# A change to a kernel

A Trainium2 kernel in raw Bass. Each change is traced through the code before it is run; then its result is given, and at the end why.

## The inputs

From the reference program:

~~~python
kernel_name = 'mk_gnn_ffn_d1_gnn_r32_d356f4'
~~~

The reference program's inputs, by name, type and shape:

~~~text
x: float32 [10000, 512]
src: int32 [10000]
dst: int32 [10000]
L0_gnn_W_self: float32 [3, 512, 512]
L0_gnn_W_neigh: float32 [3, 512, 512]
L0_gnn_b: float32 [3, 512]
L0_ffn_Wg: float32 [512, 8]
L0_ffn_W1: float32 [8, 512, 64]
L0_ffn_b1: float32 [8, 64]
L0_ffn_W2: float32 [8, 64, 512]
L0_ffn_b2: float32 [8, 512]
L0_ffn_ln_g: float32 [512]
L0_ffn_ln_b: float32 [512]
L0_ffn_out_g: float32 [512]
L0_ffn_out_b: float32 [512]
~~~

## The kernel

This version passes the check below. Parts that the changes do not touch are left out, as marked.

~~~python
from contextlib import ExitStack
import concourse.bass as bass
from concourse import mybir
ALU = mybir.AluOpType
ACT = mybir.ActivationFunctionType
AX = mybir.AxisListType
F32 = mybir.dt.float32
F16 = mybir.dt.float16
BF16 = mybir.dt.bfloat16
I32 = mybir.dt.int32
U32 = mybir.dt.uint32
P = 128
N = 10000
E = 10000
D = 512
KC = D // P
LAYERS = 3
EXPERTS = 8
HIDDEN = 64
EPT = P - 1
T = -(-E // EPT)
TN = -(-N // P)
NLAST = N - (TN - 1) * P
NP_, NF = 80, N // 80
SLOTS = T * P
N_FIRST = 2
STEP_GATE = 26
STEP_INFO = 16
STEP_SLOTS = 20
STEP_SCATTER = 48
STEP_TABLES = 71
def WSTEP(m):
    return 2 + 4 * (m - N_FIRST)
# ... lines 34 to 36 left out
CARRY = 2.0 ** 14
WUP = 2.0 ** 12
LN_UP = 2.0 ** 10
H_UP = 2.0 ** 14
FF_UP = 2.0 ** 5
# ... lines 42 to 49 stand in the diff
    def __init__(self, t, run=0):
        self.t, self.run = t, run
    def __add__(self, n):
        return Tile(self.t + n, self.run)
    @property
# ... lines 55 to 59 left out
    def slot(self, ring):
        return self.t % ring
    @property
    def group(self):
        return self.t // GROUP
    @property
    def place(self):
        return self.t % GROUP
# ... lines 68 to 76 stand in the diff
            if 0 <= step + off < tiles:
                f(Tile(step + off, run))
def run_tiles(tiles, stages, run=0):
    offs = [o for o, _ in stages]
    run_steps(tiles, stages, -max(max(offs), 0), tiles - min(min(offs), 0), run)
# ... lines 82 to 86 left out
        for at, f, arg in jobs:
# ... lines 88 to 90 left out
def after(eng, sem, n):
    if n > 0:
        eng.wait_ge(sem, n)
# ... lines 94 to 109 left out
        self.ylo = sem("p0_ylo")
        self.sp = sem("p0_own")
# ... lines 112 to 126 left out
        self.rr = sem("relu")
# ... lines 128 to 132 left out
        self.tr = sem("turned")
# ... lines 134 to 136 left out
        self.ylo = sem("ylo")
        self.sp = sem("own")
        self.sev = sem("self")
class FfnSems:
    def __init__(self, sem):
        self.out = [sem(f"f3_out{i}") for i in range(2)]
        self.x2 = sem("f3_x2")
# ... lines 144 to 150 left out
        self.xn = sem("f3_xn")
        self.xhi = sem("f3_xhi")
        self.xlo = sem("f3_xlo")
        self.tx = sem("f3_tx")
        self.txc = sem("f3_txc")
        self.gate = sem("f3_gate")
# ... lines 157 to 162 left out
        self.w48 = sem("f3_w48")
        self.pad = sem("f3_pad")
        self.wt = sem("f3_wt")
        self.wtt = sem("f3_wtt")
        self.up = sem("f3_up")
        self.gel = sem("f3_gel")
        self.spread = sem("f3_spread")
        self.hs = sem("f3_hs")
        self.fhi = sem("f3_fhi")
        self.flo = sem("f3_flo")
        self.down = sem("f3_down")
        self.bnz = sem("f3_bnz")
        self.aggz = sem("f3_aggz")
        self.zv = sem("f3_zv")
# ... lines 177 to 180 left out
def build(nc, x, src, dst, W_self, W_neigh, b, Wg, W1, b1, W2, b2, ln_g, ln_b, out_g, out_b, out):
    with ExitStack() as ctx:
        def sb(name, shape, dt=F32):
            return ctx.enter_context(nc.sbuf_tensor(name, shape, dt))
        def ps(name, shape, dt=F32):
            return ctx.enter_context(nc.psum_tensor(name, shape, dt))
        def sem(name):
            return ctx.enter_context(nc.semaphore(name))
        def dram(name, shape, dt):
            return nc.dram_tensor(name, shape, dt)
# ... lines 191 to 196 stand in the diff
        WT = {n: sb(f"w_{n}", [P, 2, KC, D], F16) for n in NAMES}
        wg16 = sb("wg16", [P, KC, 2 * EXPERTS], F16)
        b2s = sb("b2s", [P, D], F16)
        spread = sb("spread", [P, D], F16)
        iden_up = sb("iden_up", [P, P], F16)
        raw = sb("raw", [P, 2, KC, D])
        sq = sb("sq", [P, KC, D])
        ups = sb("ups", [P, 16])
        downs = sb("downs", [P, 16])
        nrm = sb("nrm", [P, 16])
        cmax = sb("cmax", [P, 16])
        bias = sb("bias", [P, LAYERS, D])
        b1b = sb("b1b", [P, D])
# ... lines 210 to 226 left out
        iden = sb("iden", [P, P])
        iden16 = sb("iden16", [P, P], F16)
# ... lines 229 to 257 left out
        HH = [sb(f"HH{i}", [P, 2, D], F16) for i in range(2)]
        HT = [sb(f"HT{i}", [P, 2, KC, P], F16) for i in range(2)]
        YB = [sb(f"YB{i}", [P, 2 * D], F16) for i in range(2)]
        SB = [sb(f"SB{i}", [P, D]) for i in range(2)]
        ss = sb("ss", [P, 2])
        ssm = sb("ssm", [P, 2])
        scl = sb("scl", [P, 2])
# ... lines 265 to 273 stand in the diff
        psS = [ps(f"psS{i}", [P, D]) for i in range(2)]
        s_const = sem("s_const")
# ... lines 276 to 291 left out
        s_wgain = sem("s_wgain")
# ... lines 293 to 297 left out
        s_sc = [sem(f"s_scat{i}") for i in range(2)]
        s_nload = sem("s_nload")
# ... lines 300 to 305 stand in the diff
            return v if dt is F32 else v.bitcast(dt)
# ... lines 307 to 332 left out
        C = {n: i for i, n in enumerate(NAMES)}
        CG, CB = 8, 9
        FINAL = 10
        ctx.enter_context(nc.allow_non_contiguous_dma(reason="the layernorm's gain and bias, as columns"))
# ... lines 337 to 339 left out
        f3 = FfnSems(sem)
# ... lines 341 to 358 stand in the diff
            late_at[0] = at + n
            v = late[0:parts, at:at + n]
            return v if dt is F32 else v.bitcast(dt)
        mvb = lt(4 * GROUP).rearrange("p (i t two) -> p i t two", i=2, two=2)
        vvb = lt(4 * GROUP).rearrange("p (i t two) -> p i t two", i=2, two=2)
        pwb = lt(4 * GROUP).rearrange("p (i t two) -> p i t two", i=2, two=2)
        nbb = lt(2 * GROUP).rearrange("p (i t) -> p i t", i=2)
        r2b = lt(4 * GROUP).rearrange("p (i t) -> p i t", i=4)
        ezb = lt(4 * GROUP).rearrange("p (i t) -> p i t", i=4)
        lgb = lt(2 * GROUP * EXPERTS).rearrange("p (i t e) -> p i t e", i=2, t=GROUP)
        gvb = lt(2 * GROUP * 8).rearrange("p (i t e) -> p i t e", i=2, t=GROUP)
        gib = lt(2 * GROUP * 8, U32).rearrange("p (i t e) -> p i t e", i=2, t=GROUP)
        gapb = lt(2 * GROUP).rearrange("p (i t) -> p i t", i=2)
        thb = lt(2 * GROUP).rearrange("p (i t) -> p i t", i=2)
        hotb = lt(4 * GROUP * EXPERTS).rearrange("p (i t k e) -> p i t k e", i=2, t=GROUP, k=2)
# ... lines 374 to 381 stand in the diff
        st6b = sb("st6b", [P, 6])
        psX = psT[0]
        psWT = psT[1].rearrange("p a c n -> p (a c n)")
        psG = psA[1]
        psH = psY[0]
        psW = psY[1]
        psO = psS
        def products(eng, acc, lhs, w, stop=True):
            n = 0
            for c in range(KC):
                for a, bpart in ((0, 0), (0, 1), (1, 0)):
                    mm = eng.matmul(acc, lhs[:, a, c, :], w[:, bpart, c, :], start=(n == 0),
                                    stop=(stop and n == 3 * KC - 1))
                    n += 1
            return mm
        @block.sync
        def _(sp):
# ... lines 399 to 409 left out
            for l in range(LAYERS):
                sp.dma_start(bias[:, l, :], b[l, :].partition_broadcast(P)).then_inc(s_bload, 16)
            sp.dma_start(b1b[:, :], b1.rearrange("e h -> (e h)").partition_broadcast(P)).then_inc(s_bload, 16)
# ... lines 413 to 415 left out
            for i in range(6):
                sp.dma_start(b2r[EXPERTS * i:EXPERTS * (i + 1), :], b2[:, :]).then_inc(s_bload, 16)
            def load_weight(m):
# ... lines 419 to 442 left out
            def store(t):
                rows = P if not (t.t == TN - 1) else NLAST
                sp.wait_ge(s.yhi, (t + 1).n)
                sp.wait_ge(s.ylo, (t + 1).n)
# ... lines 447 to 454 stand in the diff
                q = ph[l - 1]
# ... lines 456 to 461 left out
                def store_self(t, s=s, l=l):
                    sp.wait_ge(s.sev, (t + 1).n)
                    sp.dma_start(Sd[l][bass.ds(t.t * P, P), :], SB[t.slot(2)][:, :]).then_inc(s.s2[t.slot(2)], 16)
# ... lines 465 to 480 left out
        def _(pool):
# ... lines 482 to 486 left out
            def link(ins):
                n[0] += 1
                ins.then_inc(s_pl, 1)
                pool.wait_ge(s_pl, n[0])
# ... lines 491 to 552 left out
            for l in (1, 2, 3):
# ... lines 554 to 560 left out
                def gather(t, s=s, l=l):
# ... lines 562 to 566 left out
                def by_node(t, s=s, l=l):
# ... lines 568 to 583 left out
                def put_y(t, s=s, l=l):
                    i = t.slot(2)
                    pool.wait_ge(s.yhi, (t + 1).n)
                    pool.wait_ge(s.ylo, (t + 1).n)
# ... lines 588 to 596 left out
            def pow_of_group(t):
# ... lines 598 to 606 left out
            def norm3(t):
# ... lines 608 to 614 left out
            def zr_of(t):
                t = t.own
                i = t.slot(2)
                pool.wait_ge(f3.aggz, (t + 1).n)
                after(pool, f3.o, (t + -1).n)
                pool.tensor_scalar(zv[:, i:i + 1], zm[:, i, 1:2], ezb[:, t.group % 4, t.place:t.place + 1], None, ALU.add
                                   ).then_inc(f3.zv, 1)
                pool.wait_ge(f3.zv, (t + 1).n)
                pool.tensor_tensor(zr[:, i:i + 1], zv[:, i:i + 1], halfpow[:, 1:2], ALU.pow).then_inc(f3.zr, 1)
            def put_out(t):
# ... lines 625 to 629 left out
                        pool.wait_ge(f3.prior[k], 16 * ((TN + 1 - k) // 2))
# ... lines 631 to 638 stand in the diff
        def _(act):
            act.wait_ge(s_bload, 16 * 15)
            def squares(m):
                name = NAMES[m]
                act.wait_ge(s_wload[m % 2], 64 * (m // 2 + 1))
                if name == "w1":
                    act.wait_ge(s_wgain, 1)
                after(act, s_cn, m)
                act.activation(sqw, raw[:, m % 2, :, :], ACT.Square).then_inc(s_sq, 1)
                if name == "w2":
                    act.activation(sqb2[:, :], b2r[0:EXPERTS, :], ACT.Square).then_inc(s_sqb, 1)
# ... lines 650 to 653 left out
            def gate_squares():
                act.wait_ge(s_wgain, 2)
# ... lines 656 to 662 left out
            def hi0(t):
# ... lines 664 to 666 left out
                act.activation(HH[i][:, 0, :], R[i][:, :], ACT.Copy, scale=LN_UP).then_inc(s.hhi, 1)
# ... lines 668 to 679 left out
            def carry_hi(t, l):
                s = ph[l]
                i, nxt = t.slot(2), t + 1
                if t.t == T - 1:
                    return
                act.wait_ge(s.agg, (t + 1).n)
                o = nxt.slot(GRING)
                act.wait_ge(s.g[o], nxt.landed(GRING))
                act.activation(G[o][0:1, 0:D], psA[0 if l == 3 else i][0:1, :], ACT.Copy, scale=1.0 / CARRY
                               ).then_inc(s.chi, 1)
            def relu(t, l):
                s = ph[l]
                i = t.slot(2)
                act.wait_ge(s.r, (t + 1).n)
                if l < 3:
                    after(act, s.hlo, (t + -1).n)
                else:
                    after(act, f3.x2, (t.own + -1).n)
                act.activation(RR[i][:, :], R[i][:, :], ACT.Relu).then_inc(s.rr, 1)
            def hhi(t, l):
# ... lines 700 to 704 left out
                act.activation(HH[i][:, 0, :], RR[i][:, :], ACT.Copy, scale=scl[:, i:i + 1]).then_inc(s.hhi, 1)
            def first_carry(l):
                act.wait_ge(ph[l].g[0], Tile(0, l - 1).landed(GRING))
                act.activation(G[0][0:1, :], G[0][0:1, :], ACT.Copy, scale=0.0).then_inc(ph[l].c0, 1)
# ... lines 709 to 713 left out
            def carry_rest_in(t):
# ... lines 715 to 720 left out
            def sum_squares3(t):
# ... lines 722 to 725 left out
            def xn(t):
                t = t.own
                i, g = t.slot(2), t.group % 2
                act.wait_ge(f3.nb, t.group + 1)
                after(act, f3.xlo, (t + -1).n)
                act.activation(XN[i], X2[t.slot(X2_RING)], ACT.Identity, bias=nbb[:, g, t.place:t.place + 1],
                               scale=pwb[:, g, t.place, 0:1]).then_inc(f3.xn, 1)
            def xhi(t):
                t = t.own
                i = t.slot(2)
                act.wait_ge(f3.xn, (t + 1).n)
                after(act, f3.tx, (t + -1).n)
# ... lines 738 to 746 stand in the diff
                    return
                g, k = t.group, t.place + 1
                act.wait_ge(f3.gap, g + 1)
                after(act, f3.w48, g - 1)
# ... lines 751 to 776 stand in the diff
            def link(ins):
                n[0] += 1
                ins.then_inc(s_dv, 1)
                dve.wait_ge(s_dv, n[0])
# ... lines 781 to 804 left out
                return dve.tensor_scalar(ups[:, c:c + 1], ups[:, c:c + 1], WUP, W2_MOST if c == C["w2"] else None,
                                         ALU.mult, *([ALU.min] if c == C["w2"] else []))
# ... lines 807 to 855 left out
            def weight_lo(m):
                dve.wait_ge(s_scale, m + 1)
                dve.wait_ge(s_whi, m + 1)
                parts = WT[NAMES[m]]
                dve.scalar_tensor_tensor(parts[:, 1, :, :].rearrange("p c n -> p (c n)"),
                                         raw[:, m % 2, :, :].rearrange("p c n -> p (c n)"), ups[:, m:m + 1],
                                         parts[:, 0, :, :].rearrange("p c n -> p (c n)"),
                                         ALU.mult, ALU.subtract).then_inc(s_wlo, 1)
            def gain():
# ... lines 865 to 872 left out
                dve.tensor_scalar(small[:, 0:1], ones[:, 0:1], 1.0, None, ALU.mult).then_inc(s_wgain, 1)
            def gate_gain():
                for c in range(KC):
                    link(dve.tensor_scalar(wgs[:, c, :], wgr[:, c, :], gcol[:, c:c + 1], None, ALU.mult))
                dve.tensor_scalar(small[:, 0:1], ones[:, 0:1], 1.0, None, ALU.mult).then_inc(s_wgain, 1)
# ... lines 878 to 881 left out
            def gate_parts():
                link(scales(CG, 9))
                link(dve.tensor_scalar(wg16[:, :, 0:EXPERTS], wgs[:, :, :], ups[:, CG:CG + 1], None, ALU.mult))
                link(dve.scalar_tensor_tensor(wg16[:, :, EXPERTS:2 * EXPERTS], wgs[:, :, :], ups[:, CG:CG + 1],
                                              wg16[:, :, 0:EXPERTS], ALU.mult, ALU.subtract))
                c1 = C["w1"]
                link(dve.tensor_scalar(small[:, 3:4], nrm[:, c1:c1 + 1], ROOT_D, small[:, 2:3], ALU.mult, ALU.add))
                link(dve.tensor_scalar(small[:, 3:4], small[:, 3:4], 1.0, None, ALU.max))
                link(dve.tensor_scalar(expo[:, :], small[:, 3:4].bitcast(U32), 0x7F800000, None, ALU.bitwise_and))
# ... lines 891 to 907 stand in the diff
                link(dve.tensor_scalar(downs[:, CB:CB + 1], ups[:, CB:CB + 1], 1.0 / CONF_UP, None, ALU.mult))
                link(dve.tensor_scalar(small[:, 7:8], ups[:, CB:CB + 1], ups[:, c2:c2 + 1], None, ALU.mult))
                link(dve.tensor_scalar(iden_up[:, :], iden[:, :], small[:, 7:8], 1.0 / LN_UP, ALU.mult, ALU.mult))
                link(dve.tensor_scalar(ups[:, at], small[:, 7:8], 1.0 / CONF_UP, None, ALU.mult))
                link(dve.tensor_scalar(downs[:, at], small[:, 7:8], small[:, 7:8], 4.0 * LN_EPS / CONF_UP ** 2,
# ... lines 913 to 918 left out
            def bias2_parts():
                rows = 6 * EXPERTS
                at = slice(FINAL, FINAL + 1)
# ... lines 922 to 972 left out
            def ylo(t, l):
# ... lines 974 to 1003 left out
            def free_slots(t):
                for c in range(5):
                    at = bass.ds((t + -STEP_SLOTS).t * 5 + c, 1)
# ... lines 1007 to 1036 left out
            run_plan(TN,
                     [(2, norm0), (0, lambda t: ylo(t, 0)), (1, lambda t: turn(t, 0)), (3, stats0),
                      (0, lambda t: sev(t, 0))],
                     [(WSTEP(m) + 2, weight_norm, m) for m in rest] + [(WSTEP(m) + 3, weight_scale, m) for m in rest]
                     + [(WSTEP(m) + 4, weight_lo, m) for m in rest]
# ... lines 1042 to 1048 stand in the diff
                        (STEP_SCATTER - 1, slots_turned, None), (STEP_TABLES, slot_table_loaded, None),
                        (STEP_TABLES + 2, tables, None)],
# ... lines 1051 to 1057 left out
            def carry_lo(t, l):
# ... lines 1059 to 1063 left out
                dve.scalar_tensor_tensor(G[o][0:1, D:2 * D], psA[0 if l == 3 else i][0:1, :], 1.0 / CARRY,
                                         G[o][0:1, 0:D], ALU.mult, ALU.subtract).then_inc(s.clo, 1)
            def combine(t, l):
                s = ph[l]
                i = t.slot(2)
                if l == 1:
                    dve.wait_ge(s.x[i], t.landed(2))
                else:
                    dve.wait_ge(s.xs[i], Tile(t.t, l - 2).landed(2))
                dve.wait_ge(s.agg, (t + 1).n)
                if l == 3 and not (t.t == T - 1):
                    dve.wait_ge(s.chi, (t + 1).n - t.run)
                after(dve, s.rr, (t + -1).n)
                dve.scalar_tensor_tensor(R[i][:, :], psA[0 if l == 3 else i][:, :], invs[:, l - 1, t.t:t.t + 1],
                                         Sl[i][:, :], ALU.mult, ALU.add).then_inc(s.r, 1)
# ... lines 1079 to 1084 left out
            def sum_floor(t, l):
# ... lines 1086 to 1089 left out
                up = 1.0 if l == 3 else H_UP ** -2
                dve.tensor_scalar(ssm[:, i:i + 1], ss[:, i:i + 1], 1e-24, up, ALU.max, ALU.mult).then_inc(s.ss, 1)
            def hlo(t, l):
# ... lines 1093 to 1095 left out
                dve.scalar_tensor_tensor(HH[i][:, 1, :], RR[i][:, :], scl[:, i:i + 1], HH[i][:, 0, :],
                                         ALU.mult, ALU.subtract).then_inc(s.hlo, 1)
            for l in (1, 2):
                run_tiles(T, [(5, lambda t, l=l: one_hot(t, l)), (2, lambda t, l=l: hlo(t, l)), (0, lambda t, l=l: ylo(t, l)),
                                      (1, lambda t, l=l: turn(t, l)), (3, lambda t, l=l: carry_lo(t, l)),
# ... lines 1101 to 1107 stand in the diff
                dve.wait_ge(s.rr, (t + 1).n)
                t = t.own
                dve.wait_ge(s.xg[i], t.landed(2))
                after(dve, f3.o, (t + (1 - X2_RING)).n)
                dve.scalar_tensor_tensor(X2[q], RR[i][:, :], scl[:, i:i + 1], X[i][:, :], ALU.mult, ALU.add
                                         ).then_inc(f3.x2, 1)
            def x2_stats(t):
                t = t.own
                dve.wait_ge(f3.x2, (t + 1).n)
                dve.bn_stats(st6[:, :], X2[t.slot(X2_RING)]).then_inc(f3.bnx, 1)
            def x2_mean_var(t):
                t = t.own
                dve.wait_ge(f3.bnx, (t + 1).n)
                dve.bn_aggr(mvb[:, t.group % 2, t.place, :], st6[:, :]).then_inc(f3.aggx, 1)
            def group_vars(t):
# ... lines 1123 to 1129 left out
                dve.tensor_scalar(vvb[:, i, 0:k, 0], mvb[:, i, 0:k, 1], (1.0 + LN_EPS) / LN_UP ** 2, (LN_EPS / LN_UP) ** 2,
                                  ALU.mult, ALU.add)
                dve.tensor_scalar(vvb[:, i, 0:k, 1], mvb[:, i, 0:k, 1], LN_EPS, None, ALU.add).then_inc(f3.lnv, 1)
            def group_scales(t):
                t = t.own
                if not t.ends_group:
                    return
# ... lines 1137 to 1142 stand in the diff
                                              ALU.mult, ALU.mult))
                dve.scalar_tensor_tensor(ezb[:, q, 0:k], r2b[:, q, 0:k], downs[:, FINAL:FINAL + 1], r2b[:, q, 0:k],
                                         ALU.mult, ALU.mult)
                dve.scalar_tensor_tensor(nbb[:, i, 0:k], mvb[:, i, 0:k, 0], -1.0, pwb[:, i, 0:k, 0], ALU.mult, ALU.mult
                                         ).then_inc(f3.nb, 1)
            def xlo(t):
                t = t.own
                i = t.slot(2)
                dve.wait_ge(f3.xhi, (t + 1).n)
                dve.tensor_tensor(HH[i][:, 1, :], XN[i], HH[i][:, 0, :], ALU.subtract).then_inc(f3.xlo, 1)
            def logits(t):
                t = t.own
                dve.wait_ge(f3.gate, (t + 1).n)
                dve.scalar_tensor_tensor(lgb[:, t.group % 2, t.place, :], psG[:, 0:EXPERTS], downs[:, CG:CG + 1], bgb[:, :],
                                         ALU.mult, ALU.add).then_inc(f3.logit, 1)
            def largest(t):
# ... lines 1159 to 1167 left out
            def gaps(t):
# ... lines 1169 to 1175 left out
                dve.tensor_tensor(gapb[:, i, 0:k], gvb[:, i, 0:k, 0], gvb[:, i, 0:k, 1], ALU.subtract).then_inc(f3.gap, 1)
            def hots(t):
# ... lines 1178 to 1183 left out
                dve.tensor_tensor(hotb[:, i, 0:k, :, :],
                                  iota_row[:, 0:EXPERTS].unsqueeze(1).unsqueeze(1).to_broadcast([P, k, 2, EXPERTS]),
                                  gib[:, i, 0:k, 0:2].unsqueeze(3).to_broadcast([P, k, 2, EXPERTS]), ALU.is_equal
                                  ).then_inc(f3.hot, 1)
            def confidences(t):
                t = t.own
                if not t.ends_group:
                    return
                g, k = t.group, t.place + 1
                i, q = g % 2, g % 4
                dve.wait_ge(f3.th, g + 1)
                link(dve.scalar_tensor_tensor(prb[:, 0:k, 0], thb[:, i, 0:k], 1.0, r2b[:, q, 0:k], ALU.add, ALU.mult))
                link(dve.scalar_tensor_tensor(prb[:, 0:k, 1], r2b[:, q, 0:k], 2.0, prb[:, 0:k, 0], ALU.mult, ALU.subtract))
# ... lines 1197 to 1203 stand in the diff
                        "p t (k e) -> p t k e", k=2), hotb[:, i, 0:k, :, :],
# ... lines 1205 to 1221 stand in the diff
                dve.bn_stats(st6b[:, :], psO[t.slot(2)][:, :]).then_inc(f3.bnz, 1)
            def z_mean_var(t):
# ... lines 1224 to 1226 left out
                dve.bn_aggr(zm[:, t.slot(2), :], st6b[:, :]).then_inc(f3.aggz, 1)
            def z_gain(t):
# ... lines 1229 to 1233 left out
            def result(t):
# ... lines 1235 to 1237 left out
                dve.wait_ge(f3.zr, (t + 1).n)
                if t.t >= 2:
# ... lines 1240 to 1249 stand in the diff
            pe.wait_ge(s_constv, 1)
            def tp(o, i, rows):
                return pe.transpose(o, i, iden[0:rows, 0:rows])
# ... lines 1253 to 1257 left out
            for k, a in enumerate((eCOL, eSLOT, eDEG, eDST, eSRC)):
                mm = tp(psA[1][:, k * T:(k + 1) * T], a, T)
            mm.then_inc(s_tabp, 1)
            pe.wait_ge(s_bm, 1)
            def bias_products():
                m = C["w1"]
                pe.wait_ge(s_wload[m % 2], 64 * (m // 2 + 1))
                for c in range(KC):
                    mm = pe.matmul(psA[1][:, :], bmat[:, c, :], raw[:, m % 2, c, :], start=(c == 0), stop=(c == KC - 1))
                mm.then_inc(s_ffb, 1)
                pe.wait_ge(s_cmax, m)
                for c in range(KC):
                    mm = pe.matmul(psA[0][:, 0:EXPERTS], bmat[:, c, :], wgr[:, c, :], start=(c == 0), stop=(c == KC - 1))
                mm.then_inc(s_ffb, 1)
            def square_sums(m):
# ... lines 1273 to 1275 left out
                for c in range(KC):
                    mm = pe.matmul(psA[0][:, :], ones16[:, :], sqw[:, c, :], start=(c == 0),
                                   stop=(c == KC - 1 and name != "w2"))
                if name == "w2":
                    pe.wait_ge(s_sqb, 1)
                    mm = pe.matmul(psA[0][:, :], ones16[0:EXPERTS, :], sqb2[:, :], start=False, stop=True)
                mm.then_inc(s_cn, 1)
            def gate_sums():
                pe.wait_ge(s_sq, 9)
                pe.wait_ge(s_cmax, 8)
                for c in range(KC):
                    mm = pe.matmul(psA[0][:, 0:EXPERTS], ones16[:, :], sqw[:, 0, EXPERTS * c:EXPERTS * (c + 1)], start=(c == 0),
# ... lines 1288 to 1294 left out
            def turn_nodes():
                pe.wait_ge(s_tab, 5)
                for k, a in enumerate((nSL, node_no[:, :], nDG)):
                    mm = tp(psA[1][0:NF, k * NP_:(k + 1) * NP_], a, NP_)
# ... lines 1299 to 1306 left out
            def turn(t, l):
# ... lines 1308 to 1312 left out
                for a in range(2):
                    for c in range(KC):
                        mm = pe.transpose(psT[i][:, a, c, :], HH[i][:, a, c * P:(c + 1) * P], iden16[:, :])
# ... lines 1316 to 1322 left out
            def own(t, l):
# ... lines 1324 to 1326 left out
                products(pe, psS[i][:, :], HT[i], WT[f"s{l}"]).then_inc(s.sp, 1)
# ... lines 1328 to 1334 left out
            def aggregate(t, l):
                s = ph[l]
                i = t.slot(2)
                g = t.slot(GRING)
                pe.wait_ge(s.g[g], t.landed(GRING))
                pe.wait_ge(s.smat, (t + 1).n)
                if t.t == 0:
                    pe.wait_ge(s.c0, t.run + 1)
                else:
                    pe.wait_ge(s.clo, t.n - t.run)
                back = 0 if l == 3 else -1
                after(pe, s.r, (t + back).n)
                acc = psA[0 if l == 3 else i][:, :]
                pe.matmul(acc, Sm[g][:, :], G[g][:, 0:D], start=True, stop=False)
                pe.matmul(acc, Sm[g][:, :], G[g][:, D:2 * D], start=False, stop=True).then_inc(s.agg, 1)
# ... lines 1350 to 1352 left out
            def turn_x(t):
                t = t.own
                i = t.slot(2)
                pe.wait_ge(f3.xhi, (t + 1).n)
                pe.wait_ge(f3.xlo, (t + 1).n)
                after(pe, f3.txc, t.t)
                for a in range(2):
# ... lines 1360 to 1411 stand in the diff
                o = (t + 1).slot(GRING)
                pe.wait_ge(s.r, (t + 1).n)
                pe.wait_ge(s.chi, (t + 1).n - t.run)
# ... lines 1415 to 1422 stand in the diff
def kernel(**inputs):
# ... lines 1424 to 1439 left out
~~~

## The check

Each version is built for the chip and then run in the instruction-level simulator with its race detector on. The run must end, and the outputs must be finite and agree with the reference within bounds. A version can fail by a data race, a semaphore race, a deadlock, NaN or inf, wrong values, a read of memory that it has not written, or a refusal by the build. The simulator fills memory that was never written with NaN and refuses most reads of bytes that still belong to an earlier tile.

## Change 1, to the kernel above

~~~diff
--- before.py
+++ after.py
@@ -42,8 +42,7 @@
 CONF_UP = 2.0 ** 6
 W2_MOST = 2.0 ** 18
 GROUP = 4
-FFN_RING = 8
-X2_RING = 16
+X2_RING = 18
 Y_LN, Y_H = 2.0 ** 8, 2.0 ** 13
 ROOT_D = 22.63
 class Tile:
@@ -68,9 +67,17 @@
     @property
     def ends_group(self):
         return self.place == GROUP - 1 or self.t == T - 1
+    @property
+    def group_end(self):
+        return min((self.group + 1) * GROUP, T)
+    @property
+    def chunks(self):
+        return range(self.t, (self.group + 1) * GROUP if self.t == T - 1 else self.t + 1)
     def landed(self, ring):
         before = self.run * ((T + ring - 1 - self.t % ring) // ring)
         return 16 * (self.t // ring + 1 + before)
+def width(q):
+    return min(GROUP, T - q // GROUP * GROUP) * P
 def run_steps(tiles, stages, begin, end, run=0):
     for step in range(begin, end):
         for off, f in stages:
@@ -191,6 +198,7 @@
         Yd = [dram(f"y_rows{l}", [N, 2 * D], F16) for l in range(LAYERS)]
         Sd0 = dram("self_rows0", [N, D], F32)
         Sd = [None] + [dram(f"self_rows{l}", [SLOTS, D], F32) for l in (1, 2)]
+        b1d = dram("inner_bias", [D], F32)
         info = dram("node_info", [N, 2], F32)
         table = dram("slot_table", [SLOTS, 2], F32)
         NAMES = ["n0", "s0", "n1", "s1", "n2", "s2", "w1", "w2"]
@@ -265,9 +273,7 @@
         st6 = sb("st6", [P, 6])
         mv = sb("mv", [P, 2, 2])
         minus = sb("minus", [P, P], F16)
-        c2row = sb("c2row", [P, P], F16)
-        b1s = sb("b1s", [P, D], F16)
-        b1h = sq[0:2, 3, 0:D // 2].bitcast(F16)
+        b1T = sb("b1T", [P, KC])
         psA = [ps(f"psA{i}", [P, D]) for i in range(2)]
         psT = [ps(f"psT{i}", [P, 2, KC, P], F16) for i in range(2)]
         psY = [ps(f"psY{i}", [P, D]) for i in range(2)]
@@ -300,6 +306,7 @@
         s_tload = sem("s_tload")
         s_tinit = sem("s_tinit")
         s_scat_in = sem("s_scat_in")
+        s_b1 = [sem(f"s_b1_{i}") for i in range(2)]
         s_tables = sem("s_tables")
         def view(at, parts, n, dt=F32):
             v = area[0:parts, at:at + n]
@@ -341,18 +348,15 @@
         def ring(at, n):
             return [area[:, at + D * i:at + D * (i + 1)] for i in range(n)]
         X2 = ring(0, X2_RING)
-        XN = ring(16 * D, 2)
-        GEL = ring(18 * D, 2)
+        XN = ring(18 * D, 2)
         Z = ring(20 * D, 2)
-        rawf = raw.rearrange("p a c n -> p (a c n)")
-        OUT = [rawf[:, D * i:D * (i + 1)] for i in range(2)]
-        FH = [rawf[:, D * (2 + i):D * (3 + i)].bitcast(F16).rearrange("p (a n) -> p a n", a=2) for i in range(2)]
-        HS = [rawf[:, D * (4 + i):D * (5 + i)] for i in range(2)]
-        HTR = []
-        for name in ("n0", "s0"):
-            flat = WT[name].rearrange("p a c n -> p (a c n)")
-            HTR += [flat[:, 2 * D * i:2 * D * (i + 1)].rearrange("p (a c n) -> p a c n", a=2, c=KC) for i in range(4)]
-        late = WT["n1"].rearrange("p a c n -> p (a c n)").bitcast(F32)
+        OUT = [sq[:, i, :] for i in range(2)]
+        HS = [sq[:, 2 + i, :] for i in range(2)]
+        GEL = [SB[i][:, :] for i in range(2)]
+        FHG = [raw[:, i, :, :].rearrange("p c n -> p (c n)").bitcast(F16).rearrange("p (a m n) -> p a m n", a=2, m=KC)
+               for i in range(2)]
+        HTG = [WT[name] for name in ("n0", "s0", "n1", "s1")]
+        late = YB[1].bitcast(F32)
         late_at = [0]
         def lt(n, dt=F32, parts=P):
             at = late_at[0]
@@ -374,8 +378,8 @@
         prb = lt(2 * GROUP).rearrange("p (t k) -> p t k", k=2)
         phb = lt(GROUP, F16).rearrange("p (t k) -> p t k", k=2)
         plb = lt(2 * GROUP).rearrange("p (t k) -> p t k", k=2)
-        W128 = lt(GROUP * P, F16).rearrange("p (i t n) -> p i t n", i=2, t=GROUP)
-        WTT = [lt(P // 2, F16) for i in range(4)]
+        W128 = YB[0].rearrange("p (i t n) -> p i t n", i=2, t=GROUP)
+        WTT = [HT[i // 2].rearrange("p a c n -> p a (c n)")[:, i % 2, :] for i in range(3)]
         zr = sb("zr", [P, 2])
         zv = sb("zv", [P, 2])
         zm = sb("zm", [P, 2, 2])
@@ -447,8 +451,15 @@
                 sp.dma_start(Yd[0][bass.ds(t.t * P, rows), :], YB[t.slot(2)][0:rows, :]).then_inc(s.ys[t.slot(2)], 16)
                 sp.wait_ge(s.sev, (t + 1).n)
                 sp.dma_start(Sd0[bass.ds(t.t * P, rows), :], SB[t.slot(2)][0:rows, :]).then_inc(s.s2[t.slot(2)], 16)
+            def inner_bias_out():
+                sp.wait_ge(s_wgain, 1)
+                sp.dma_start(b1d.rearrange("(a n) -> a n", a=1), b1b[0:1, :]).then_inc(s_b1[0], 16)
+            def inner_bias_in():
+                sp.wait_ge(s_b1[0], 16)
+                sp.dma_start(b1T[:, :], b1d.rearrange("(c p) -> p c", p=P)).then_inc(s_b1[1], 16)
             run_plan(TN, [(4, load_x), (0, store)],
-                     [(-2, load_weight, 2), (-2, load_weight, 3)]
+                     [(-2, load_weight, 2), (-2, load_weight, 3), (WSTEP(C["w1"]) + 3, inner_bias_out, None),
+                      (WSTEP(C["w1"]) + 5, inner_bias_in, None)]
                      + [(WSTEP(m - 1) + 1, load_weight, m) for m in range(4, len(NAMES))])
             for l in (1, 2):
                 s = ph[l]
@@ -631,8 +642,8 @@
                 pool.indirect_dma_start(out[:, :], bass.IndirectOffsetOnAxis(ap=poutT[:, t.t:t.t + 1], axis=0),
                                         OUT[i], None, bounds_check=node_limit, oob_is_err=False, compute_op=ALU.add
                                         ).then_inc(f3.out[i], 16)
-            run_tiles(T, [(7, gather), (5, by_node), (4, norm3), (3, pow_of_group), (-9, zr_of),
-                          (-10, put_out)], 2)
+            run_tiles(T, [(7, gather), (5, by_node), (4, norm3), (3, pow_of_group), (-13, zr_of),
+                          (-14, put_out)], 2)
             for i in range(2):
                 pool.wait_ge(f3.out[i], 16 * ((T + 1 - i) // 2))
         @block.scalar
@@ -738,9 +749,10 @@
                 act.activation(HH[i][:, 0, :], XN[i], ACT.Copy).then_inc(f3.xhi, 1)
             def txc(t):
                 t = t.own
+                at = slice(t.place * P, (t.place + 1) * P)
                 act.wait_ge(f3.tx, (t + 1).n)
-                after(act, f3.down, (t + (1 - FFN_RING)).n)
-                act.activation(HTR[t.slot(FFN_RING)], psX[:, :, :, :], ACT.Copy).then_inc(f3.txc, 1)
+                after(act, f3.down, GROUP * (t.group - 3))
+                act.activation(HTG[t.group % 4][:, :, :, at], psX[:, :, :, :], ACT.Copy).then_inc(f3.txc, 1)
             def gate_tanh(t):
                 t = t.own
                 if not t.ends_group:
@@ -751,26 +763,30 @@
                 act.activation(thb[:, g % 2, 0:k], gapb[:, g % 2, 0:k], ACT.Tanh, scale=0.5).then_inc(f3.th, 1)
             def weights_in(t):
                 t = t.own
-                i = t.slot(4)
-                act.wait_ge(f3.wt, (t + 1).n)
-                after(act, f3.down, (t + -3).n)
-                act.activation(WTT[i][:, :], psWT[:, 0:P], ACT.Copy).then_inc(f3.wtt, 1)
+                if not t.ends_group:
+                    return
+                g, w = t.group, width(t.t)
+                act.wait_ge(f3.wt, g + 1)
+                after(act, f3.down, GROUP * (g - 2))
+                act.activation(WTT[g % 3][:, 0:w], psWT[:, 0:w], ACT.Copy).then_inc(f3.wtt, 1)
             def gelu(t):
-                t = t.own
-                i = t.slot(2)
-                act.wait_ge(f3.up, (t + 1).n)
-                after(act, f3.hs, (t + -1).n)
                 c = C["w1"]
-                act.activation(GEL[i], psH[:, :], ACT.Gelu_apprx_tanh, scale=downs[:, c:c + 1]).then_inc(f3.gel, 1)
+                for q in t.own.chunks:
+                    act.wait_ge(f3.up, q + 1)
+                    after(act, f3.hs, q - 1)
+                    act.activation(GEL[q % 2][:, 0:width(q)], psH[:, 0:width(q)], ACT.Gelu_apprx_tanh,
+                                   bias=b1T[:, q % KC:q % KC + 1], scale=downs[:, c:c + 1]).then_inc(f3.gel, 1)
             def fhi(t):
                 t = t.own
-                i = t.slot(2)
-                act.wait_ge(f3.hs, (t + 1).n)
-                after(act, f3.down, (t + -1).n)
-                act.activation(FH[i][:, 0, :], HS[i], ACT.Copy).then_inc(f3.fhi, 1)
-            run_tiles(T, [(4, lambda t: carry_hi(t, 3)), (-2, txc), (-8, fhi), (4, lambda t: relu(t, 3)),
-                          (4, sum_squares3), (4, carry_rest_in), (-7, weights_in), (-1, xn), (-1, xhi),
-                          (-3, gate_tanh), (-7, gelu)], 2)
+                for q in t.chunks:
+                    act.wait_ge(f3.hs, q + 1)
+                    after(act, f3.down, GROUP * (t.group - 1))
+                    act.activation(FHG[t.group % 2][:, 0, q % KC, 0:width(q)], HS[q % 2][:, 0:width(q)], ACT.Copy
+                                   ).then_inc(f3.fhi, 1)
+            act.wait_ge(s_b1[1], 16)
+            run_tiles(T, [(4, lambda t: carry_hi(t, 3)), (-2, txc), (-9, fhi), (4, lambda t: relu(t, 3)),
+                          (4, sum_squares3), (4, carry_rest_in), (-5, weights_in), (-1, xn), (-1, xhi),
+                          (-3, gate_tanh), (-8, gelu)], 2)
         @block.vector
         def _(dve):
             n = [0]
@@ -891,17 +907,9 @@
                 link(dve.tensor_scalar(downs[:, CB:CB + 1], expo[:, :].bitcast(F32), 0.5 / FF_UP, None, ALU.mult))
                 link(dve.tensor_scalar(ups[:, CB:CB + 1].bitcast(U32), expo[:, :], 0x7F800000, None, ALU.bitwise_xor))
                 link(dve.tensor_scalar(ups[:, CB:CB + 1], ups[:, CB:CB + 1], FF_UP, None, ALU.mult))
-            def bias1_parts():
-                c1 = C["w1"]
+            def carry_back():
                 link(dve.memset(minus[:, :], 0.0))
                 link(dve.memset(minus[0:1, 0:1], -CARRY))
-                link(dve.memset(c2row[:, :], CARRY))
-                link(dve.memset(b1s[:, :], 0.0))
-                link(dve.tensor_scalar(sq[0:2, 0, :], b1b[0:2, :], ups[0:2, c1:c1 + 1], LN_UP / CARRY, ALU.mult, ALU.mult))
-                link(dve.tensor_copy(b1h, sq[0:2, 0, :]))
-                link(dve.tensor_tensor(sq[0:2, 1, :], sq[0:2, 0, :], b1h, ALU.subtract))
-                link(dve.tensor_scalar(sq[0:2, 2, :], b1h, iden[0:2, 0:1], None, ALU.mult))
-                link(dve.scalar_tensor_tensor(b1s[0:2, :], sq[0:2, 1, :], iden[0:2, 1:2], sq[0:2, 2, :], ALU.mult, ALU.add))
             def last_scales():
                 c1, c2 = C["w1"], C["w2"]
                 at = slice(FINAL, FINAL + 1)
@@ -1042,7 +1050,7 @@
                      + [(WSTEP(C["w1"]), gain, None), (WSTEP(C["w1"]) + 1, gate_gain, None),
                         (STEP_GATE + 2, gate_norm, None),
                         (STEP_GATE + 3, gate_parts, None),
-                        (STEP_GATE + 5, bias1_parts, None), (STEP_GATE + 7, last_scales, None),
+                        (STEP_GATE + 5, carry_back, None), (STEP_GATE + 7, last_scales, None),
                         (STEP_GATE + 9, bias2_parts, None),
                         (STEP_SLOTS - 2, unplaced_nodes, None),
                         (STEP_SLOTS, node_ranks, None), (STEP_SLOTS + NF // 5, slots_by_node, None),
@@ -1101,7 +1109,6 @@
                                       (3, lambda t, l=l: combine(t, l)), (3, lambda t, l=l: sum_squares(t, l)),
                                       (3, lambda t, l=l: sum_floor(t, l)), (0, lambda t, l=l: sev(t, l))], l - 1)
             s = ph[3]
-            dve.memset(W128[:, :, :, 6 * EXPERTS:P], 0.0).then_inc(f3.pad, 1)
             def x2(t):
                 i, q = t.slot(2), t.slot(X2_RING)
                 dve.wait_ge(s.sc, (t + 1).n)
@@ -1137,6 +1144,9 @@
                 g, k = t.group, t.place + 1
                 i, q = g % 2, g % 4
                 dve.wait_ge(f3.pw, g + 1)
+                if g == 0:
+                    dve.wait_ge(s.ylo, 2 * T)
+                    dve.memset(W128[:, :, :, 6 * EXPERTS:P], 0.0).then_inc(f3.pad, 1)
                 after(dve, f3.xn, GROUP * (g - 1))
                 after(dve, f3.zv, GROUP * (g - 3))
                 link(dve.scalar_tensor_tensor(r2b[:, q, 0:k], pwb[:, i, 0:k, 1], 0.5 * CONF_UP / LN_UP, pwb[:, i, 0:k, 0],
@@ -1197,7 +1207,7 @@
                 link(dve.tensor_copy(phb[:, 0:k, :], prb[:, 0:k, :]))
                 link(dve.tensor_tensor(plb[:, 0:k, :], prb[:, 0:k, :], phb[:, 0:k, :], ALU.subtract))
                 dve.wait_ge(f3.hot, g + 1)
-                after(dve, f3.wt, GROUP * (g - 1))
+                after(dve, f3.wt, g - 1)
                 for j in range(3):
                     part = plb if j == 2 else prb
                     w = dve.tensor_tensor(W128[:, i, 0:k, 2 * EXPERTS * j:2 * EXPERTS * (j + 1)].rearrange(
@@ -1205,17 +1215,20 @@
                                           part[:, 0:k, :].unsqueeze(3).to_broadcast([P, k, 2, EXPERTS]), ALU.mult)
                 w.then_inc(f3.w48, 1)
             def hs(t):
-                t = t.own
-                i = t.slot(2)
-                dve.wait_ge(f3.gel, (t + 1).n)
-                dve.wait_ge(f3.spread, (t + 1).n)
-                dve.scalar_tensor_tensor(HS[i], GEL[i], downs[:, CB:CB + 1], psW[:, :], ALU.mult, ALU.mult
-                                         ).then_inc(f3.hs, 1)
+                for q in t.own.chunks:
+                    w = slice(0, width(q))
+                    dve.wait_ge(f3.gel, q + 1)
+                    dve.wait_ge(f3.spread, q + 1)
+                    after(dve, f3.fhi, q - 1)
+                    dve.scalar_tensor_tensor(HS[q % 2][:, w], GEL[q % 2][:, w], downs[:, CB:CB + 1], psW[:, w],
+                                             ALU.mult, ALU.mult).then_inc(f3.hs, 1)
             def flo(t):
                 t = t.own
-                i = t.slot(2)
-                dve.wait_ge(f3.fhi, (t + 1).n)
-                dve.tensor_tensor(FH[i][:, 1, :], HS[i], FH[i][:, 0, :], ALU.subtract).then_inc(f3.flo, 1)
+                for q in t.chunks:
+                    w = slice(0, width(q))
+                    parts = FHG[t.group % 2][:, :, q % KC, w]
+                    dve.wait_ge(f3.fhi, q + 1)
+                    dve.tensor_tensor(parts[:, 1, :], HS[q % 2][:, w], parts[:, 0, :], ALU.subtract).then_inc(f3.flo, 1)
             def z_stats(t):
                 t = t.own
                 dve.wait_ge(f3.down, (t + 1).n)
@@ -1240,10 +1253,10 @@
                     dve.wait_ge(f3.out[i], (t + -2).landed(2))
                 dve.scalar_tensor_tensor(OUT[i], Z[i], zr[:, i:i + 1], X2[t.slot(X2_RING)], ALU.mult, ALU.add
                                          ).then_inc(f3.o, 1)
-            run_tiles(T, [(-8, hs), (3, x2), (2, group_scales), (-4, confidences), (3, x2_stats),
-                          (4, lambda t: combine(t, 3)), (-3, logits), (-8, flo), (-3, largest), (3, x2_mean_var),
+            run_tiles(T, [(-9, hs), (3, x2), (2, group_scales), (-4, confidences), (3, x2_stats),
+                          (4, lambda t: combine(t, 3)), (-3, logits), (-9, flo), (-3, largest), (3, x2_mean_var),
                           (-3, largest_index), (6, lambda t: one_hot(t, 3)), (-3, gaps), (3, group_vars),
-                          (-9, z_stats), (-3, hots), (-9, z_mean_var), (-10, result), (-9, z_gain), (-1, xlo)], 2)
+                          (-13, z_stats), (-3, hots), (-13, z_mean_var), (-14, result), (-13, z_gain), (-1, xlo)], 2)
         @block.tensor
         def _(pe):
             pe.wait_ge(s_const, 1)
@@ -1360,52 +1373,60 @@
                     for c in range(KC):
                         mm = pe.transpose(psX[:, a, c, :], HH[i][:, a, c * P:(c + 1) * P], iden16[:, :])
                 mm.then_inc(f3.tx, 1)
+            def turned(t):
+                return HTG[t.group % 4][:, :, :, t.place * P:(t.place + 1) * P]
             def gate(t):
                 t = t.own
                 pe.wait_ge(f3.txc, (t + 1).n)
                 after(pe, f3.logit, t.t)
-                products(pe, psG[:, 0:EXPERTS], HTR[t.slot(FFN_RING)], wg16.rearrange("p c (a e) -> p a c e", a=2)
+                products(pe, psG[:, 0:EXPERTS], turned(t), wg16.rearrange("p c (a e) -> p a c e", a=2)
                          ).then_inc(f3.gate, 1)
             def turn_w(t):
                 t = t.own
-                pe.wait_ge(f3.w48, t.group + 1)
-                after(pe, f3.wtt, t.t)
+                if not t.ends_group:
+                    return
+                g = t.group
+                pe.wait_ge(f3.w48, g + 1)
+                after(pe, f3.wtt, g)
                 pe.wait_ge(f3.pad, 1)
-                pe.transpose(psWT[:, 0:P], W128[:, t.group % 2, t.place, :], iden16[:, :]).then_inc(f3.wt, 1)
+                for j in range(t.place + 1):
+                    mm = pe.transpose(psWT[:, j * P:(j + 1) * P], W128[:, g % 2, j, :], iden16[:, :])
+                mm.then_inc(f3.wt, 1)
             def up(t):
                 t = t.own
-                h = HTR[t.slot(FFN_RING)]
-                w = WT["w1"]
-                after(pe, f3.gel, t.t)
-                for m in range(KC):
-                    cols = slice(m * P, (m + 1) * P)
-                    first = True
+                h, w = HTG[t.group % 4], WT["w1"]
+                pe.wait_ge(f3.txc, t.group_end)
+                for q in t.chunks:
+                    cols = slice(q % KC * P, (q % KC + 1) * P)
+                    after(pe, f3.gel, q)
+                    n = 0
                     for c in range(KC):
                         for a, bpart in ((0, 0), (1, 0), (0, 1)):
-                            pe.matmul(psH[:, cols], w[:, bpart, c, cols], h[:, a, c, :], start=first, stop=False)
-                            first = False
-                    mm = pe.matmul(psH[:, cols], b1s[:, cols], c2row[:, :], start=False, stop=True)
-                mm.then_inc(f3.up, 1)
+                            mm = pe.matmul(psH[:, 0:width(q)], w[:, bpart, c, cols], h[:, a, c, 0:width(q)],
+                                           start=(n == 0), stop=(n == 3 * KC - 1))
+                            n += 1
+                    mm.then_inc(f3.up, 1)
             def spread_w(t):
                 t = t.own
-                pe.wait_ge(f3.wtt, (t + 1).n)
-                after(pe, f3.hs, t.t)
-                for m in range(KC):
-                    mm = pe.matmul(psW[:, m * P:(m + 1) * P], spread[:, m * P:(m + 1) * P], WTT[t.slot(4)][:, :],
-                                   start=True, stop=True)
-                mm.then_inc(f3.spread, 1)
+                pe.wait_ge(f3.wtt, t.group + 1)
+                for q in t.chunks:
+                    cols = slice(q % KC * P, (q % KC + 1) * P)
+                    after(pe, f3.hs, q)
+                    pe.matmul(psW[:, 0:width(q)], spread[:, cols], WTT[t.group % 3][:, 0:width(q)], start=True, stop=True
+                              ).then_inc(f3.spread, 1)
             def down(t):
                 t = t.own
                 i = t.slot(2)
-                h = HTR[t.slot(FFN_RING)]
-                pe.wait_ge(f3.fhi, (t + 1).n)
-                pe.wait_ge(f3.flo, (t + 1).n)
+                at = slice(t.place * P, (t.place + 1) * P)
+                h = turned(t)
+                pe.wait_ge(f3.fhi, (t.group + 1) * GROUP)
+                pe.wait_ge(f3.flo, (t.group + 1) * GROUP)
                 after(pe, f3.o1, (t + -1).n)
-                products(pe, psO[i][:, :], FH[i].rearrange("p a (c n) -> p a c n", c=KC), WT["w2"], stop=False)
+                products(pe, psO[i][:, :], FHG[t.group % 2][:, :, :, at], WT["w2"], stop=False)
                 for a in range(2):
                     for c in range(KC):
                         pe.matmul(psO[i][:, c * P:(c + 1) * P], h[:, a, c, :], iden_up[:, :], start=False, stop=False)
-                pe.matmul(psO[i][:, :], WTT[t.slot(4)][:, :], b2s[:, :], start=False, stop=True).then_inc(f3.down, 1)
+                pe.matmul(psO[i][:, :], WTT[t.group % 3][:, at], b2s[:, :], start=False, stop=True).then_inc(f3.down, 1)
             def carry_rest(t):
                 if t.t == T - 1:
                     return
@@ -1415,8 +1436,8 @@
                 pe.matmul(psA[0][:, :], minus[:, :], G[o][:, 0:D], start=False, stop=True,
                           skip_group_check=True).then_inc(f3.rest, 1)
             s = ph[3]
-            run_tiles(T, [(4, lambda t: aggregate(t, 3)), (-2, turn_x), (-9, down), (4, carry_rest), (-7, turn_w),
-                          (-7, up), (-7, spread_w), (-2, gate)], 2)
+            run_tiles(T, [(4, lambda t: aggregate(t, 3)), (-2, turn_x), (-13, down), (4, carry_rest), (-5, turn_w),
+                          (-8, up), (-8, spread_w), (-2, gate)], 2)
 _INS = ['x', 'src', 'dst', 'L0_gnn_W_self', 'L0_gnn_W_neigh', 'L0_gnn_b', 'L0_ffn_Wg', 'L0_ffn_W1', 'L0_ffn_b1',
         'L0_ffn_W2', 'L0_ffn_b2', 'L0_ffn_ln_g', 'L0_ffn_ln_b', 'L0_ffn_out_g', 'L0_ffn_out_b']
 _OUTS = [((N, D), 'float32')]
~~~

### Trace

1. The hunks in order.
   - Constants: `FFN_RING` goes, `X2_RING` 16 to 18.
   - `Tile` gains `group_end` and `chunks`; new `width(q)`.
   - New DRAM `b1d`, SBUF `b1T`, semaphores `s_b1[0..1]`; `c2row`, `b1s`, `b1h` go.
   - Aliases move: OUT and HS to `sq`, GEL to `SB`, FHG to `raw`, HTG to weights n0, s0, n1, s1, `late` to `YB[1]`, W128 to `YB[0]`, WTT to `HT`.
   - SP: two bias DMAs. Pool: offsets -13 and -14.
   - ACT: `weights_in`, `gelu`, `fhi` per group or chunk; `txc` writes into the group's HTG.
   - DVE: `carry_back`, moved pad memset, `hs`, `flo`, `w48` guard, offsets.
   - PE: `turn_w`, `up`, `spread_w`, `down`, offsets.

2. Counts. T = ceil(10000/127) = 79, so groups 0..19, the last with tiles 76, 77, 78. `chunks` gives one q per tile, and for t = 78 `range(78, 80)`, so q runs 0..79. `width(q)` is 512, and 384 for q = 76..79. `group_end` is 79 for the last group. Increments of `up`, `gel`, `spread`, `hs`, `fhi`, `flo` total 80. `down` waits for `(t.group + 1) * GROUP`, 80 at the end. They agree.

3. Shapes. `raw[:, i]` is 2048 fp32, or 4096 fp16 = 2·4·512. `YB[0]` is 1024 fp16 = 2·4·128. `YB[1]` as fp32 has 512 columns. The `lt` sum is 16+16+16+8+16+16+64+64+64+8+8+128+8+4+8 = 444, which fits. HT viewed as `p a (c n)` gives 512 fp16 per part, and three parts are taken. The X2 ring ends at 18D, where XN starts; Z stays at 20D. SBUF use shrinks.

4. Arithmetic of `up`. The stationary operand is `w[:, bpart, c, cols]`, the moving one `h[:, a, c, 0:width(q)]`, giving chunk q%4 of the hidden units by up to 512 tokens, one 2 KiB bank. The Trainium skill (PSUM) sets exactly that limit of 512 fp32 columns. Each chunk is a complete group, n = 0..11, with `start` on the first. Nothing else is open in psH.

5. Does the bias still have the right value? Formerly `b1s` held b1b·ups·LN_UP/CARRY and `c2row` CARRY, and the sum went through `downs[c1]`. ACT now adds bias after scale, so it needs the unscaled b1b. `b1T[:, m]` is b1d[128m + p], matching row p of chunk m. `inner_bias_out` waits `s_wgain` 1, which `gain` posts; the update of b1b itself lies in left-out lines. The read-back waits `s_b1[0]` 16 and ACT waits `s_b1[1]` 16. SP waits at step 21 for DVE step 18, with w1 loaded at SP step 15, so no cycle.

6. PE against ACT for group g. A stage with offset -k runs tile t at step t+k. `txc(4g+3)` is step 4g+5; `up(4g)` at 4g+8 waits for it. `confidences(4g+3)` is step 4g+7, `turn_w` and `weights_in` 4g+8, `spread_w(4g)` 4g+8 after `turn_w`. `gelu(4g)` is 4g+8, `hs` and `fhi` 4g+9. `fhi(4g+3)` is 4g+12 and `down(4g)` 4g+13. All waits look backward or to an earlier place in the same step.

7. Ring reuse.
   - HTG: `after(act, f3.down, GROUP * (t.group - 3))` means group g-4 finished; its last `down` is step 4g, the write 4g+2.
   - FHG: `GROUP * (t.group - 1)` covers group g-2, whose last `down` is step 4g+8, the write 4g+9.
   - WTT ring of 3: `GROUP * (g - 2)` covers group g-3.
   - W128: `after(dve, f3.wt, g - 1)` covers group g-2.
   - X2: x2(t) at step t-3 waits for result(t-18), step t-4.
   - ezb: group_scales(g) at 4g+1 needs `zv` of tile 4g-13, pool step 4g.

   All hold.

8. Chunk buffers. `gelu(q)` waits `hs` ≥ q-1, so hs(q-2) has read GEL. `hs(q)` waits `fhi` ≥ q-1, and flo(q-2) is earlier on DVE than hs(q-1), whose completion `hs(q)` knows through its wait on `spread`, since `spread_w(q)` waits `hs` ≥ q. `up(q)` waits `gel` ≥ q and `spread_w(q)` waits `hs` ≥ q, so the single psH and psW are free. psWT is free by `after(pe, f3.wtt, g)`.

9. Can the double chunk at t = 78 lock? PE at step 86 runs up(78), up(79), spread(78), spread(79). up(79) needs gelu(78), which needs up(78) and hs(76). spread(79) needs hs(78), in DVE step 87. DVE step 86 needs down(73), earlier than `up` in the PE step, and fhi(77), earlier than `gelu` in the ACT step. hs(78) then has gel 79 and spread 79. gelu(79) needs up(79) and, of `hs`, only hs(77), and hs(79) needs fhi(77). The chain advances.

10. Partial last group. Only places 0..2 of HTG and WTT are written and `width` limits readers to 384 columns; `down` slices by place. No unwritten column is read. W128's pad columns are set at g = 0, and `turn_w` waits `f3.pad`.

11. Old owners of aliased memory. HTG: `txc` follows `tx`, and PE issued the weight matmuls earlier; the Trainium skill (TensorE) says matmuls complete in program order. HT: its reads precede `wt` on the same engine. YB[1]: the first `mvb` write descends from x2, combine, aggregate and the layer 3 gather, which needs every Y row stored; the gather's waits are left out. YB[0]: the memset waits `f3.pw` on that chain and `s.ylo` 2·T. The unprefixed semaphore names and `.n` counting over runs fit exactly 2T increments.

12. SB as GEL: the last `store_self` DMA reads SB[0] for tile 78 of layer 2, while gelu(0) writes SB[0] at ACT step 8. gelu waits on `up` and `s_b1`, with no `s2` wait printed. The reload of the Sd[2] rows and its waits on `s2` are left out, so the printed lines neither close nor prove this.

13. `sq` as OUT and HS: the printed users are the weight phase and the removed bias1_parts. The scratch outputs of `sum_squares3` and the layer 1 and 2 versions are left out. The put_out DMA reads OUT[i], and `result` waits `f3.out` before rewriting it.

14. `carry_back` keeps `minus`, which `carry_rest` uses. The dropped `c2row` and `b1s` have no reader left in `up`.

15. Every printed count, ring and shape closes. The riskiest new access is GEL in SB against the last self-row store, whose ordering rests on left-out waits; next are the `sq` aliases. The riskiest printed one, FHG reuse, closes at `after(act, f3.down, GROUP * (t.group - 1))`. The forecast is a pass, with a race as the main alternative.

Verdict before the run: it passes the check (chance of passing: 72 in 100).

### Result

The version deadlocked.

~~~text
DeadlockException: Deadlock detected!
simulate(): machine quiescent with 37 timeline(s) still parked — deadlock:
  core 0 I-18747: parked on SemWait { wait: SyncWait { sync_type: semaphore, id: 221, ant_name: Some("f3_zv"), wait_mode: sem_ge_imm, wait_value: Some(64), wait_reg: None }, receive_overhead_ns: 7 }
  core 0 I-34520: parked on SemWait { wait: SyncWait { sync_type: semaphore, id: 202, ant_name: Some("f3_logit"), wait_mode: sem_ge_imm, wait_value: Some(74), wait_reg: None }, receive_overhead_ns: 29 }
[cut]
~~~

## Trying a fix

The first wait, `f3_zv` at 64, is `after(dve, f3.zv, GROUP * (g - 3))` with g = 19. Group 19 is short, so tile 78 ends it and `group_scales` runs at DVE step 76, not 77. It needs `zv` of tile 63, which Pool posts in its step 76 after `aggz` 64. `z_mean_var` of tile 63 posts that count later in DVE step 76, behind the blocked wait. The new offset -13 brought this about. The second wait, `f3_logit` at 74, is PE's `gate` of tile 74, waiting for `logits` of tile 73 in the same DVE step. The message is cut there. The repair tried here posts `aggz` before `group_scales`, keeping the guard that protects `ezb`. Moving both z stages needs no larger ring; `hs` must stay first for PE's `spread_w` of chunk 79.

~~~diff
--- before.py
+++ after.py
@@ -1254,8 +1254,9 @@
                 dve.scalar_tensor_tensor(OUT[i], Z[i], zr[:, i:i + 1], X2[t.slot(X2_RING)], ALU.mult, ALU.add
                                          ).then_inc(f3.o, 1)
-            run_tiles(T, [(-9, hs), (3, x2), (2, group_scales), (-4, confidences), (3, x2_stats),
+            run_tiles(T, [(-9, hs), (3, x2), (-13, z_stats), (-13, z_mean_var), (2, group_scales),
+                          (-4, confidences), (3, x2_stats),
                           (4, lambda t: combine(t, 3)), (-3, logits), (-9, flo), (-3, largest), (3, x2_mean_var),
                           (-3, largest_index), (6, lambda t: one_hot(t, 3)), (-3, gaps), (3, group_vars),
-                          (-13, z_stats), (-3, hots), (-13, z_mean_var), (-14, result), (-13, z_gain), (-1, xlo)], 2)
+                          (-3, hots), (-14, result), (-13, z_gain), (-1, xlo)], 2)
         @block.tensor
         def _(pe):
~~~

At DVE step 76 `aggz` reaches 64 before `group_scales`, so Pool can post `zv` 64. `z_stats` now waits earlier for `down`, whose printed DVE inputs come from earlier steps; at step 87 the leading `hs` still frees PE. No count or allocation changes. Left-out waits in `z_mean_var`, and the `SB` and `sq` aliases that the deadlock may have hidden, are the remaining risks; they seem smaller than the case for a pass. Chance of passing: 85 in 100.

The patched version passed the check.

The run confirms that moving `z_stats` and `z_mean_var` ends the deadlock, with no race reported; the patched version was not run on a chip. It cures the fault: the `ezb` guard stays. `group_scales` and later DVE stages now queue behind the wait for `down`. "`hs` must stay first" is too strong: it need only precede `z_stats`.

## Why change 1 failed

The rule is from the code: a stage cannot wait, even through another engine, for what its own queue issues later. Full groups call `group_scales` in step 4g + 1 and keep one step of slack; the short group loses it. In the passing kernel offset -9 put `zr_of(63)` in step 72. A chip would hang too (not run): the Trainium skill on TensorE gives VectorE a strict FIFO queue.

The trace in hindsight. Step 7 went wrong: "group_scales(g) at 4g+1 needs `zv` of tile 4g-13, pool step 4g." This is right for full groups. It was assumed to hold for g = 19 without running the last trip, although step 2 had already found tiles 76, 77, 78 there, and `ends_group` includes `self.t == T - 1`.

Step 7's "All hold" and step 15's "Every printed count, ring and shape closes" fall with it. Step 6's "All waits look backward or to an earlier place in the same step" is also false for the last group: `spread_w` of chunk 79 is in PE step 86 and waits for `hs(78)` in DVE step 87. Step 9 works that wait out, and it was not the deadlock. Step 9 tested the short last group only for the doubled chunk, and step 10 only for columns, never for the stages that look ahead. The race suspected in step 12 stands on lines that the patched version keeps unchanged, and that version passed the simulator.

To carry over. When a change lengthens a pipeline whose ring waits count in groups, compute the step of both ends of each wait for the short last group as well, since each tile it lacks takes one step of slack where a stage that runs at the group's end waits for an earlier group. Follow the wait through the other engine to what that engine waits for in turn, then compare stage order where the steps are equal.
